# A bound on outstanding embedding gathers in the GpSimd queue of the DLRM tower kernel

A Trainium2 kernel in raw Bass, reviewed for correctness before it was run.

## The reference

~~~python
import numpy as np
import jax
import jax.numpy as jnp
def _softmax(x, axis=-1):
    return jax.nn.softmax(x, axis=axis)
def _gelu(x):
    return jax.nn.gelu(x, approximate=True)
def _silu(x):
    return jax.nn.silu(x)
def _sigmoid(x):
    return jax.nn.sigmoid(x)
def _layernorm(x, axis=-1, eps=1e-05):
    m = jnp.mean(x, axis=axis, keepdims=True)
    v = jnp.var(x, axis=axis, keepdims=True)
    return (x - m) / jnp.sqrt(v + eps)
def _scatter_add(tgt, idx, src, axis=0):
    return tgt.at[idx].add(src)
def _segment_sum(src, seg, n):
    return jax.ops.segment_sum(src, seg, n)
kernel_name = 'mk_dlrm_tower_d1_rec_r8_e07e4a'
def setup_inputs(seed: int=0):
    np.random.seed(seed)
    _w = jnp.asarray
    def _rec_inputs():
        import jax
        import jax.numpy as jnp
        _tk = jax.random.key(seed)
        dense_ctx = jax.random.normal(jax.random.fold_in(_tk, 190), (512, 16), jnp.float32)
        ids = jnp.stack([jax.random.randint(jax.random.fold_in(_tk, 200 + f), (512,), 0, v, jnp.int32) for f, v in enumerate([1250, 12500, 1250, 1250, 1000, 1000, 1000, 12500, 12500, 125000, 1000, 1250, 12500, 12500, 1000, 1250, 12500, 1250, 1000, 1250, 12500, 12500, 1000, 1000, 1000, 1250, 1250])], axis=1)
        tbl_0 = 0.05 * jax.random.normal(jax.random.fold_in(_tk, 500 + 0), (1250, 128), jnp.float32)
        tbl_1 = 0.05 * jax.random.normal(jax.random.fold_in(_tk, 500 + 1), (12500, 128), jnp.float32)
        tbl_2 = 0.05 * jax.random.normal(jax.random.fold_in(_tk, 500 + 2), (1250, 128), jnp.float32)
        tbl_3 = 0.05 * jax.random.normal(jax.random.fold_in(_tk, 500 + 3), (1250, 128), jnp.float32)
        tbl_4 = 0.05 * jax.random.normal(jax.random.fold_in(_tk, 500 + 4), (1000, 128), jnp.float32)
        tbl_5 = 0.05 * jax.random.normal(jax.random.fold_in(_tk, 500 + 5), (1000, 128), jnp.float32)
        tbl_6 = 0.05 * jax.random.normal(jax.random.fold_in(_tk, 500 + 6), (1000, 128), jnp.float32)
        tbl_7 = 0.05 * jax.random.normal(jax.random.fold_in(_tk, 500 + 7), (12500, 128), jnp.float32)
        tbl_8 = 0.05 * jax.random.normal(jax.random.fold_in(_tk, 500 + 8), (12500, 128), jnp.float32)
        tbl_9 = 0.05 * jax.random.normal(jax.random.fold_in(_tk, 500 + 9), (125000, 128), jnp.float32)
        tbl_10 = 0.05 * jax.random.normal(jax.random.fold_in(_tk, 500 + 10), (1000, 128), jnp.float32)
        tbl_11 = 0.05 * jax.random.normal(jax.random.fold_in(_tk, 500 + 11), (1250, 128), jnp.float32)
        tbl_12 = 0.05 * jax.random.normal(jax.random.fold_in(_tk, 500 + 12), (12500, 128), jnp.float32)
        tbl_13 = 0.05 * jax.random.normal(jax.random.fold_in(_tk, 500 + 13), (12500, 128), jnp.float32)
        tbl_14 = 0.05 * jax.random.normal(jax.random.fold_in(_tk, 500 + 14), (1000, 128), jnp.float32)
        tbl_15 = 0.05 * jax.random.normal(jax.random.fold_in(_tk, 500 + 15), (1250, 128), jnp.float32)
        tbl_16 = 0.05 * jax.random.normal(jax.random.fold_in(_tk, 500 + 16), (12500, 128), jnp.float32)
        tbl_17 = 0.05 * jax.random.normal(jax.random.fold_in(_tk, 500 + 17), (1250, 128), jnp.float32)
        tbl_18 = 0.05 * jax.random.normal(jax.random.fold_in(_tk, 500 + 18), (1000, 128), jnp.float32)
        tbl_19 = 0.05 * jax.random.normal(jax.random.fold_in(_tk, 500 + 19), (1250, 128), jnp.float32)
        tbl_20 = 0.05 * jax.random.normal(jax.random.fold_in(_tk, 500 + 20), (12500, 128), jnp.float32)
        tbl_21 = 0.05 * jax.random.normal(jax.random.fold_in(_tk, 500 + 21), (12500, 128), jnp.float32)
        tbl_22 = 0.05 * jax.random.normal(jax.random.fold_in(_tk, 500 + 22), (1000, 128), jnp.float32)
        tbl_23 = 0.05 * jax.random.normal(jax.random.fold_in(_tk, 500 + 23), (1000, 128), jnp.float32)
        tbl_24 = 0.05 * jax.random.normal(jax.random.fold_in(_tk, 500 + 24), (1000, 128), jnp.float32)
        tbl_25 = 0.05 * jax.random.normal(jax.random.fold_in(_tk, 500 + 25), (1250, 128), jnp.float32)
        tbl_26 = 0.05 * jax.random.normal(jax.random.fold_in(_tk, 500 + 26), (1250, 128), jnp.float32)
        _rk = jax.random.fold_in(_tk, 7)
        W_top1 = 0.0521996 * jax.random.normal(jax.random.fold_in(_tk, 801), (367, 512), jnp.float32)
        W_top2 = 0.0441942 * jax.random.normal(jax.random.fold_in(_tk, 802), (512, 256), jnp.float32)
        W_top3 = 0.0625 * jax.random.normal(jax.random.fold_in(_tk, 803), (256, 1), jnp.float32)
        b_top1 = jnp.zeros((512,), jnp.float32)
        b_top2 = jnp.zeros((256,), jnp.float32)
        return (dense_ctx, ids, tbl_0, tbl_1, tbl_2, tbl_3, tbl_4, tbl_5, tbl_6, tbl_7, tbl_8, tbl_9, tbl_10, tbl_11, tbl_12, tbl_13, tbl_14, tbl_15, tbl_16, tbl_17, tbl_18, tbl_19, tbl_20, tbl_21, tbl_22, tbl_23, tbl_24, tbl_25, tbl_26, W_top1, b_top1, W_top2, b_top2, W_top3)
    dense_ctx, ids, tbl_0, tbl_1, tbl_2, tbl_3, tbl_4, tbl_5, tbl_6, tbl_7, tbl_8, tbl_9, tbl_10, tbl_11, tbl_12, tbl_13, tbl_14, tbl_15, tbl_16, tbl_17, tbl_18, tbl_19, tbl_20, tbl_21, tbl_22, tbl_23, tbl_24, tbl_25, tbl_26, W_top1, b_top1, W_top2, b_top2, W_top3 = _rec_inputs()
    def _L0_rec_setup():
        import jax, jax.numpy as jnp
        import numpy as np
        key = jax.random.key(seed)
        B, F, D = (2048, 27, 128)
        inputs = jax.random.normal(key, (B, F, D), dtype=jnp.float32)
        return {'inputs': inputs, 'num_feas': F}
    _L0_rec_all = _L0_rec_setup()
    _L0_rec_in = {k: v for k, v in _L0_rec_all.items() if k in ()}
    del _L0_rec_all
    return {'dense_ctx': dense_ctx, 'ids': ids, 'tbl_0': tbl_0, 'tbl_1': tbl_1, 'tbl_2': tbl_2, 'tbl_3': tbl_3, 'tbl_4': tbl_4, 'tbl_5': tbl_5, 'tbl_6': tbl_6, 'tbl_7': tbl_7, 'tbl_8': tbl_8, 'tbl_9': tbl_9, 'tbl_10': tbl_10, 'tbl_11': tbl_11, 'tbl_12': tbl_12, 'tbl_13': tbl_13, 'tbl_14': tbl_14, 'tbl_15': tbl_15, 'tbl_16': tbl_16, 'tbl_17': tbl_17, 'tbl_18': tbl_18, 'tbl_19': tbl_19, 'tbl_20': tbl_20, 'tbl_21': tbl_21, 'tbl_22': tbl_22, 'tbl_23': tbl_23, 'tbl_24': tbl_24, 'tbl_25': tbl_25, 'tbl_26': tbl_26, 'W_top1': W_top1, 'b_top1': b_top1, 'W_top2': W_top2, 'b_top2': b_top2, 'W_top3': W_top3}
def reference(dense_ctx, ids, tbl_0, tbl_1, tbl_2, tbl_3, tbl_4, tbl_5, tbl_6, tbl_7, tbl_8, tbl_9, tbl_10, tbl_11, tbl_12, tbl_13, tbl_14, tbl_15, tbl_16, tbl_17, tbl_18, tbl_19, tbl_20, tbl_21, tbl_22, tbl_23, tbl_24, tbl_25, tbl_26, W_top1, b_top1, W_top2, b_top2, W_top3):
    import jax
    import jax.numpy as jnp
    def _L0_rec_ref(inputs, num_feas):
        import jax, jax.numpy as jnp
        import numpy as np
        dot_products = jnp.einsum('bnd,bmd->bnm', inputs, inputs)
        r, c = np.tril_indices(num_feas, k=-1)
        flat_interactions = dot_products[:, c, r]
        return flat_interactions
    e = jnp.stack([tbl_0[ids[:, 0]], tbl_1[ids[:, 1]], tbl_2[ids[:, 2]], tbl_3[ids[:, 3]], tbl_4[ids[:, 4]], tbl_5[ids[:, 5]], tbl_6[ids[:, 6]], tbl_7[ids[:, 7]], tbl_8[ids[:, 8]], tbl_9[ids[:, 9]], tbl_10[ids[:, 10]], tbl_11[ids[:, 11]], tbl_12[ids[:, 12]], tbl_13[ids[:, 13]], tbl_14[ids[:, 14]], tbl_15[ids[:, 15]], tbl_16[ids[:, 16]], tbl_17[ids[:, 17]], tbl_18[ids[:, 18]], tbl_19[ids[:, 19]], tbl_20[ids[:, 20]], tbl_21[ids[:, 21]], tbl_22[ids[:, 22]], tbl_23[ids[:, 23]], tbl_24[ids[:, 24]], tbl_25[ids[:, 25]], tbl_26[ids[:, 26]]], axis=1)
    z = _L0_rec_ref(e, 27)
    z = z.reshape(z.shape[0], -1)
    h = jnp.concatenate([z, dense_ctx], axis=1)
    h = jnp.maximum(h @ W_top1 + b_top1, 0.0)
    h = jnp.maximum(h @ W_top2 + b_top2, 0.0)
    y = h @ W_top3
    return y
_drawn_inputs = setup_inputs
def setup_inputs(seed=0):
    import zlib
    import numpy as np
    out = dict(_drawn_inputs(seed))
    spreads = {'b_top1': (0.0, 0.1), 'b_top2': (0.0, 0.1)}
    factors = {}
    for name, (base, spread) in spreads.items():
        noise = np.random.default_rng([zlib.crc32(name.encode()), seed]).standard_normal(out[name].shape)
        drawn = base * np.exp(spread * noise) if base else spread * noise
        out[name] = jnp.asarray(drawn.astype(out[name].dtype))
    for name, factor in factors.items():
        out[name] = (out[name] * factor).astype(out[name].dtype)
    return out
~~~

## The kernel before

This version passed the check below.

~~~python
import numpy as np
import concourse.bass as bass
from concourse import mybir
from contextlib import ExitStack
B = 512
F = 27
D = 128
ND = 16
H1, H2 = 512, 256
P = 128
T = B // P
SLOT = 32
GS = P // SLOT
GROUPS = P // GS
UNIT = 8
GB = 3
HS = 2
HM = HS * SLOT
HN = HS * F
UNITS = GROUPS // UNIT
BANK = 512
HALF = (F - 1) // 2
MERGED = HALF + 1
TURNED = HALF * SLOT
ROWS = HALF * F + HALF
KC = 3
KL = ROWS - (KC - 1) * P
assert 0 < KL and KL + ND <= P
CR = 125
CA = CR // 16 * 16
ROWS_OH = {4: 1000, 5: 1000, 6: 1000, 0: 1250, 10: 1000, 14: 1000, 18: 1000, 2: 1250, 22: 1000, 23: 1000, 24: 1000}
ONEHOT = list(ROWS_OH)
X = len(ONEHOT)
CHS = [r // CR for r in ROWS_OH.values()]
CHM = max(CHS)
KINDS = sorted(set(CHS))
ACT_CS = [1 if ch == KINDS[0] else 2 for ch in CHS]
DVE_CS = [ch - a for ch, a in zip(CHS, ACT_CS)]
NT = 4
GATHERED = [f for f in range(F) if f not in ONEHOT]
NG = len(GATHERED)
ORDER = ONEHOT + GATHERED
TRANS = 4
TG = [(a, min(a + TRANS, NG)) for a in range(0, NG, TRANS)]
NTG = len(TG)
EB = 3
MC = H1 // P
MC2 = H2 // P
WARM = 11
TURN_BUSY = 2
BETWEEN = [0, 1, 1, 0, 1, 1, 1, 1, 1, 1, 1]
EARLY_TR = sum(BETWEEN)
assert len(BETWEEN) == X
def fill_order():
    groups = [("tr", t, g) for t in range(T) for g in range(NTG)]
    order = []
    for n in range(X):
        order.append(("oh", n))
        order += groups[:BETWEEN[n]]
        groups = groups[BETWEEN[n]:]
    return order + groups
def tower(nc, ids, ids_t, dense_t, tbls, w1, w2, cols, pick, y):
    fp32, i32 = mybir.dt.float32, mybir.dt.int32
    ALU = mybir.AluOpType
    ACT = mybir.ActivationFunctionType
    FILLS = fill_order()
    FILL_NO = {w: i for i, w in enumerate(FILLS)}
    EARLY = FILLS[:X + EARLY_TR]
    def bank(i):
        return i % 4 if i < len(EARLY) else i % 2
    def before(i):
        return next((j for j in range(i - 1, -1, -1) if bank(j) == bank(i)), None)
    def taker(i):
        return "act" if i < len(EARLY) or i % 2 else "dve"
    def taken_of(i):
        return sum(taker(j) == taker(i) for j in range(i + 1))
    with ExitStack() as ctx:
        def sb(name, shape, dt=fp32):
            return ctx.enter_context(nc.sbuf_tensor(name, shape, dt))
        def pb(name, shape):
            return ctx.enter_context(nc.psum_tensor(name, shape, fp32))
        def sem(name):
            return ctx.enter_context(nc.semaphore(name))
        ids_sb = sb("ids_sb", [P, T, F], i32)
        ids_bc = sb("ids_bc", [P, NT, B], i32)
        table = sb("table", [CR, NT, CHM * D])
        onehot = sb("onehot", [CR, 2, CHM, B])
        row_int = sb("row_int", [P, len(KINDS), CHM], i32)
        row_nos = sb("row_nos", [P, len(KINDS), CHM])
        emb = sb("emb", [P, EB, NG, D])
        embT = sb("embT", [P, T, P, SLOT])
        ident = sb("ident", [P, P])
        prod = sb("prod", [P, 2, GROUPS, MERGED])
        pairs = sb("pairs", [P, 2, TURNED])
        pairsT = sb("pairsT", [P, T, KC, P])
        pick_sb = sb("pick_sb", [P, 3, MERGED], i32)
        w1_sb = sb("w1_sb", [P, KC, H1])
        w2_sb = sb("w2_sb", [P, MC, H2])
        cols_sb = sb("cols_sb", [P, MC + 2 * MC2])
        b1_sb = cols_sb[:, 0:MC]
        b2_sb = cols_sb[:, MC:MC + MC2]
        w3_sb = cols_sb[:, MC + MC2:MC + 2 * MC2]
        h1 = sb("h1", [P, MC, P])
        h2 = sb("h2", [P, MC2, P])
        y_sb = sb("y_sb", [1, B])
        fill = pb("fill", [P, 4, BANK])
        gram = [pb(f"gram{i}", [P, BANK]) for i in range(GB)]
        gram = [g[:, 0:UNIT * HN].rearrange("p (g j) -> p g j", j=HN) for g in gram]
        layer = [fill[:, 2 + i, :] for i in range(2)]
        sums3 = pb("sums3", [1, P])[:]
        ids_in = sem("ids_in")
        idsbc_in = [sem(f"idsbc_in{n}") for n in range(X)]
        table_in = [sem(f"table_in{n}") for n in range(X)]
        w_in = sem("w_in")
        gathered = [[sem(f"gathered{t}_{g}") for g in range(NTG)] for t in range(T)]
        row_made = sem("row_made")
        row_ready = sem("row_ready")
        ident_zero = sem("ident_zero")
        ident_ready = sem("ident_ready")
        zeros_ready = sem("zeros_ready")
        onehot_v = sem("onehot_v")
        distance_ready = sem("distance_ready")
        onehot_a = sem("onehot_a")
        filled = sem("filled")
        taken_v = sem("taken_v")
        taken_a = sem("taken_a")
        gram_ready = sem("gram_ready")
        prod_a = sem("prod_a")
        merged = sem("merged")
        columns_ready = sem("columns_ready")
        pairs_ready = sem("pairs_ready")
        turned = sem("turned")
        pairsT_a = sem("pairsT_a")
        pairsT_v = sem("pairsT_v")
        layer1_ready = sem("layer1_ready")
        h1_a = sem("h1_a")
        h1_v = sem("h1_v")
        layer2_ready = sem("layer2_ready")
        h2_a = sem("h2_a")
        h2_v = sem("h2_v")
        layer3_ready = sem("layer3_ready")
        y_ready = sem("y_ready")
        y_out = sem("y_out")
        block = ctx.enter_context(nc.Block())
        @block.sync
        def _(sp):
            def load_onehot(n):
                f = ONEHOT[n]
                if n >= NT:
                    sp.wait_ge(filled, FILL_NO[("oh", n - NT)] + 1)
                sp.dma_start(ids_bc[:, n % NT, :], ids_t[f:f + 1, :].broadcast_to([P, B])).then_inc(idsbc_in[n], 16)
                rows = tbls[f].rearrange("(p c) d -> p (c d)", c=CHS[n])
                size = CHS[n] * D
                sp.dma_start(table[0:CA, n % NT, 0:size], rows[0:CA]).then_inc(table_in[n], 16)
                sp.dma_start(table[CA:CR, n % NT, 0:size], rows[CA:CR]).then_inc(table_in[n], 16)
            sp.dma_start(ids_sb[:], ids.rearrange("(t p) f -> p t f", p=P)).then_inc(ids_in, 16)
            for n in range(NT):
                load_onehot(n)
            sp.dma_start(w1_sb[:], w1).then_inc(w_in, 16)
            sp.dma_start(w2_sb[:], w2.rearrange("(c p) n -> p c n", p=P)).then_inc(w_in, 16)
            sp.dma_start(cols_sb[:], cols).then_inc(w_in, 16)
            sp.dma_start(pick_sb[:], pick).then_inc(w_in, 16)
            sp.dma_start(pairsT[KL:KL + ND, :, KC - 1, :], dense_t.rearrange("n (t b) -> n t b", t=T)).then_inc(w_in, 16)
            for n in range(NT, X):
                load_onehot(n)
            sp.wait_ge(y_ready, T)
            sp.dma_start(y, y_sb[:, :]).then_inc(y_out, 16)
            sp.wait_ge(y_out, 16)
        @block.gpsimd
        def _(pool):
            for k, ch in enumerate(KINDS):
                nc.gpsimd.iota(row_int[:, k, :], pattern=[[1, CHM]], base=0, channel_multiplier=ch).then_inc(row_made, 1)
            nc.gpsimd.memset(ident[:], 0.0).then_inc(ident_zero, 1)
            pool.wait_ge(ident_zero, 1)
            nc.gpsimd.affine_select(out=ident[:], in_=ident[:], compare_op=ALU.not_equal, fill=1.0, base=0,
                                    pattern=[[-1, P]], channel_multiplier=1).then_inc(ident_ready, 1)
            pool.wait_ge(ids_in, 16)
            for t in range(T):
                for g, (a, e) in enumerate(TG):
                    if t >= EB:
                        pool.wait_ge(filled, FILL_NO[("tr", t - EB, g)] + 1)
                    for n in range(a, e):
                        f = GATHERED[n]
                        nc.gpsimd.indirect_dma_start(
                            out=emb[:, t % EB, n, :], out_offset=None, in_=tbls[f],
                            in_offset=bass.IndirectOffsetOnAxis(ap=ids_sb[:, t, f:f + 1], axis=0),
                        ).then_inc(gathered[t][g], 16)
        def row_no(n, c):
            k = KINDS.index(CHS[n])
            return row_nos[0:CR, k, c:c + 1]
        def take_fill(eng, copy, taken, what):
            i = FILL_NO[what]
            eng.wait_ge(filled, i + 1)
            if what[0] == "oh":
                copy(embT[:, :, :, what[1]].rearrange("p t b -> p (t b)"), fill[:, bank(i), :]).then_inc(taken, 1)
            else:
                _, t, g = what
                a, e = TG[g]
                copy(embT[:, t, :, X + a:X + e],
                     fill[:, bank(i), 0:(e - a) * P].rearrange("p (n b) -> p b n", b=P)).then_inc(taken, 1)
        @block.vector
        def _(dve):
            def make_onehot(n):
                if n >= 2:
                    dve.wait_ge(filled, FILL_NO[("oh", n - 2)] + 1)
                dve.wait_ge(idsbc_in[n], 16)
                for c in range(DVE_CS[n]):
                    nc.vector.tensor_scalar(onehot[:, n % 2, c, :], ids_bc[0:CR, n % NT, :], row_no(n, c),
                                            None, ALU.is_equal).then_inc(onehot_v, 1)
            def take_transposes(*groups):
                for t, g in groups:
                    if taker(FILL_NO[("tr", t, g)]) == "dve":
                        take_fill(dve, nc.vector.tensor_copy, taken_v, ("tr", t, g))
            def take_products(t, u):
                i = t * UNITS + u
                dve.wait_ge(prod_a, i + 1)
                for k, col in enumerate((HALF, F, F + HALF)):
                    if k > 0:
                        dve.wait_ge(merged, 3 * i + k)
                    nc.vector.copy_predicated(prod[:, t % 2, u * UNIT:(u + 1) * UNIT, :],
                                              pick_sb[:, k, :].unsqueeze(1).broadcast_to([P, UNIT, MERGED]),
                                              gram[i % GB][:, :, col:col + MERGED]).then_inc(merged, 1)
            def turn(t):
                dve.wait_ge(merged, 3 * UNITS * (t + 1))
                if t >= 2:
                    dve.wait_ge(turned, t - 1)
                by_column = prod[:, t % 2, :, :].rearrange("p g c -> p c g")
                nc.vector.transpose(pairs[:, t % 2, :].rearrange("p (i c) -> p c i", c=HALF),
                                    by_column[:, 0:HALF, :]).then_inc(columns_ready, 1)
                dve.wait_ge(columns_ready, t + 1)
                nc.vector.transpose(pairs[:, t % 2, HALF * F:HALF * F + SLOT],
                                    by_column[:, HALF, :]).then_inc(pairs_ready, 1)
            def take_turned(t):
                dve.wait_ge(turned, t + 1)
                nc.vector.tensor_copy(pairsT[0:KL, t, KC - 1, :], layer[1][0:KL, 0:P]).then_inc(pairsT_v, 1)
            def take_layer1(t):
                dve.wait_ge(layer1_ready, 2 * t + 2)
                if t > 0:
                    dve.wait_ge(layer2_ready, 2 * t)
                for m in (2, 3):
                    nc.vector.tensor_scalar(h1[:, m, :], layer[1][:, (m - 2) * P:(m - 1) * P], b1_sb[:, m:m + 1],
                                            0.0, ALU.add, ALU.max).then_inc(h1_v, 1)
            def take_layer2(t):
                dve.wait_ge(layer2_ready, 2 * t + 2)
                if t > 0:
                    dve.wait_ge(layer3_ready, t)
                nc.vector.tensor_scalar(h2[:, 1, :], layer[1][:, 0:P], b2_sb[:, 1:2], 0.0, ALU.add,
                                        ALU.max).then_inc(h2_v, 1)
            def take_layer3(t):
                dve.wait_ge(layer3_ready, t + 1)
                nc.vector.tensor_copy(y_sb[:, t * P:(t + 1) * P].rearrange("o (g s) -> o s g", s=GS),
                                      sums3.rearrange("o (s g) -> o s g", s=GS)).then_inc(y_ready, 1)
            nc.vector.memset(embT[:, :, :, F:SLOT].rearrange("p t b s -> p (t b) s"), 0.0).then_inc(zeros_ready, 1)
            dve.wait_ge(row_made, len(KINDS))
            nc.vector.tensor_copy(row_nos[:], row_int[:]).then_inc(row_ready, 1)
            dve.wait_ge(row_ready, 1)
            for n in range(X):
                make_onehot(n)
            dve.wait_ge(w_in, 80)
            dve.wait_ge(zeros_ready, 1)
            for u in range(UNITS):
                take_products(0, u)
            turn(0)
            for u in range(UNITS):
                take_products(1, u)
            turn(1)
            take_turned(0)
            take_layer1(0)
            take_transposes((2, 1))
            take_layer2(0)
            take_transposes((2, 2))
            take_turned(1)
            take_layer3(0)
            take_layer1(1)
            take_transposes((2, 3))
            take_layer2(1)
            take_layer3(1)
            for u in range(UNITS):
                take_products(2, u)
            turn(2)
            take_transposes((3, 0))
            take_turned(2)
            take_transposes((3, 1))
            take_layer1(2)
            take_transposes((3, 2))
            take_layer2(2)
            take_layer3(2)
            take_transposes((3, 3))
            for u in range(UNITS):
                take_products(3, u)
            turn(3)
            take_turned(3)
            take_layer1(3)
            take_layer2(3)
            take_layer3(3)
        @block.scalar
        def _(act):
            def take_transposes(*groups):
                for t, g in groups:
                    if taker(FILL_NO[("tr", t, g)]) == "act":
                        take_fill(act, nc.scalar.copy, taken_a, ("tr", t, g))
            def take_products(t, u):
                i = t * UNITS + u
                act.wait_ge(gram_ready, i + 1)
                if t >= 2 and u == 0:
                    act.wait_ge(pairs_ready, t - 1)
                nc.scalar.copy(prod[:, t % 2, u * UNIT:(u + 1) * UNIT, :],
                               gram[i % GB][:, :, 0:MERGED]).then_inc(prod_a, 1)
            def take_turned(t):
                act.wait_ge(turned, t + 1)
                nc.scalar.copy(pairsT[:, t, 0:2, :],
                               layer[0][:, 0:2 * P].rearrange("p (k b) -> p k b", k=2)).then_inc(pairsT_a, 1)
            def take_layer1(t):
                act.wait_ge(layer1_ready, 2 * t + 1)
                if t > 0:
                    act.wait_ge(layer2_ready, 2 * t)
                for m in (0, 1):
                    nc.scalar.activation(h1[:, m, :], layer[0][:, m * P:(m + 1) * P], ACT.Relu,
                                         bias=b1_sb[:, m:m + 1]).then_inc(h1_a, 1)
            def take_layer2(t):
                act.wait_ge(layer2_ready, 2 * t + 1)
                if t > 0:
                    act.wait_ge(layer3_ready, t)
                nc.scalar.activation(h2[:, 0, :], layer[0][:, 0:P], ACT.Relu, bias=b2_sb[:, 0:1]).then_inc(h2_a, 1)
            def onehot_chunk(n):
                if n >= 2:
                    act.wait_ge(filled, FILL_NO[("oh", n - 2)] + 1)
                act.wait_ge(idsbc_in[n], 16)
                for c in range(DVE_CS[n], CHS[n]):
                    nc.scalar.activation(onehot[:, n % 2, c, :], ids_bc[0:CR, n % NT, :], ACT.Abs, bias=row_no(n, c),
                                         scale=-1.0).then_inc(distance_ready, 1)
                for c in range(DVE_CS[n], CHS[n]):
                    act.wait_ge(distance_ready, sum(ACT_CS[:n]) + c - DVE_CS[n] + 1)
                    chunk = onehot[:, n % 2, c, :]
                    nc.scalar.activation(chunk, chunk, ACT.Relu, bias=1.0, scale=-1.0).then_inc(onehot_a, 1)
            act.wait_ge(row_ready, 1)
            onehot_chunk(0)
            onehot_chunk(1)
            act.wait_ge(zeros_ready, 1)
            for what in EARLY:
                take_fill(act, nc.scalar.copy, taken_a, what)
                if what[0] == "oh" and what[1] + 2 < X:
                    onehot_chunk(what[1] + 2)
            act.wait_ge(w_in, 80)
            act.wait_ge(zeros_ready, 1)
            for u in range(UNITS):
                take_products(0, u)
            for u in range(UNITS):
                take_products(1, u)
            take_turned(0)
            take_layer1(0)
            take_transposes((2, 1))
            take_layer2(0)
            take_transposes((2, 2))
            take_turned(1)
            take_layer1(1)
            take_transposes((2, 3))
            take_layer2(1)
            for u in range(UNITS):
                take_products(2, u)
            take_transposes((3, 0))
            take_turned(2)
            take_transposes((3, 1))
            take_layer1(2)
            take_transposes((3, 2))
            take_layer2(2)
            take_transposes((3, 3))
            for u in range(UNITS):
                take_products(3, u)
            take_turned(3)
            take_layer1(3)
            take_layer2(3)
        @block.tensor
        def _(pe):
            def bank_free(i):
                j = before(i)
                if j is not None:
                    pe.wait_ge(taken_v if taker(j) == "dve" else taken_a, taken_of(j))
            def one_hot(n):
                i = FILL_NO[("oh", n)]
                bank_free(i)
                ch = CHS[n]
                pe.wait_ge(table_in[n], 32)
                for c in range(ch):
                    if c >= DVE_CS[n]:
                        pe.wait_ge(onehot_a, sum(ACT_CS[:n]) + c - DVE_CS[n] + 1)
                    else:
                        pe.wait_ge(onehot_v, sum(DVE_CS[:n]) + c + 1)
                    last = nc.tensor.matmul(fill[:, bank(i), :], table[:, n % NT, c * D:(c + 1) * D],
                                            onehot[:, n % 2, c, :], start=(c == 0), stop=(c == ch - 1))
                last.then_inc(filled, 1)
            def transposes(t, g):
                i = FILL_NO[("tr", t, g)]
                bank_free(i)
                a, e = TG[g]
                pe.wait_ge(gathered[t][g], 16 * (e - a))
                for n in range(a, e):
                    last = nc.tensor.transpose(fill[:, bank(i), (n - a) * P:(n - a + 1) * P], emb[:, t % EB, n, :],
                                               ident[:])
                last.then_inc(filled, 1)
            def products(t, u):
                i = t * UNITS + u
                if u == 0:
                    last_fill = max(FILL_NO[("tr", t, NTG - 1)], FILL_NO[("oh", X - 1)])
                    for j in (last_fill - 1, last_fill):
                        pe.wait_ge(taken_v if taker(j) == "dve" else taken_a, taken_of(j))
                if i >= GB:
                    pe.wait_ge(merged, 3 * (i - GB + 1))
                for g in range(UNIT):
                    for h in range(GS // HS):
                        b = (u * UNIT + g) * GS + HS * h
                        pair = embT[:, t, b:b + HS, :]
                        last = nc.tensor.matmul(gram[i % GB][HM * h:HM * (h + 1), g, :],
                                                pair.rearrange("p b s -> p (b s)"), pair[:, :, 0:F],
                                                start=True, stop=True)
                last.then_inc(gram_ready, 1)
            def turn(t):
                pe.wait_ge(pairs_ready, t + 1)
                if t == 0:
                    pe.wait_ge(taken_a, len(EARLY))
                else:
                    pe.wait_ge(h2_a, t)
                    pe.wait_ge(h2_v, t)
                for k in range(KC):
                    rows = KL if k == KC - 1 else P
                    last = nc.tensor.transpose(layer[k // 2][0:rows, k % 2 * P:(k % 2 + 1) * P],
                                               pairs[:, t % 2, k * P:k * P + rows], ident[:])
                last.then_inc(turned, 1)
            def layer1(t, ms):
                pe.wait_ge(pairsT_a, t + 1)
                pe.wait_ge(pairsT_v, t + 1)
                for m in ms:
                    for k in range(KC):
                        rows = KL + ND if k == KC - 1 else P
                        last = nc.tensor.matmul(layer[m // 2][:, m % 2 * P:(m % 2 + 1) * P],
                                                w1_sb[0:rows, k, m * P:(m + 1) * P], pairsT[0:rows, t, k, :],
                                                start=(k == 0), stop=(k == KC - 1))
                last.then_inc(layer1_ready, 1)
            def layer2(t):
                for m2 in range(MC2):
                    if m2 == 1:
                        pe.wait_ge(h1_v, 2 * t + 2)
                    for m in range(MC):
                        pe.wait_ge(h1_a if m < 2 else h1_v, 2 * t + (2 if m2 == 0 and m < 2 else m % 2 + 1))
                        last = nc.tensor.matmul(layer[m2][:, 0:P], w2_sb[:, m, m2 * P:(m2 + 1) * P], h1[:, m, :],
                                                start=(m == 0), stop=(m == MC - 1))
                    last.then_inc(layer2_ready, 1)
            def layer3(t):
                pe.wait_ge(h2_v, t + 1)
                pe.wait_ge(h2_a, t + 1)
                if t > 0:
                    pe.wait_ge(y_ready, t)
                for m2 in range(MC2):
                    last = nc.tensor.matmul(sums3, w3_sb[:, m2:m2 + 1], h2[:, m2, :],
                                            start=(m2 == 0), stop=(m2 == MC2 - 1))
                last.then_inc(layer3_ready, 1)
            def keep_busy(b, count):
                for _ in range(count):
                    nc.tensor.matmul(fill[:, b, :].rearrange("p (r c) -> p r c", r=4), ident[:],
                                     ident[:].unsqueeze(1).broadcast_to([P, 4, P]), start=True, stop=True)
            pe.wait_ge(ident_ready, 1)
            keep_busy(3, WARM)
            for what in EARLY:
                if what[0] == "oh":
                    one_hot(what[1])
                else:
                    transposes(what[1], what[2])
            pe.wait_ge(zeros_ready, 1)
            for u in range(UNITS):
                products(0, u)
            for u in range(UNITS):
                products(1, u)
            pe.wait_ge(w_in, 80)
            turn(0)
            layer1(0, (0, 1))
            layer1(0, (2, 3))
            transposes(2, 1)
            layer2(0)
            transposes(2, 2)
            turn(1)
            layer3(0)
            layer1(1, (0, 1))
            layer1(1, (2, 3))
            transposes(2, 3)
            layer2(1)
            layer3(1)
            for u in range(UNITS):
                products(2, u)
            transposes(3, 0)
            turn(2)
            transposes(3, 1)
            layer1(2, (0, 1))
            layer1(2, (2, 3))
            transposes(3, 2)
            layer2(2)
            layer3(2)
            transposes(3, 3)
            for u in range(UNITS):
                products(3, u)
            keep_busy(0, TURN_BUSY)
            turn(3)
            layer1(3, (0, 1))
            layer1(3, (2, 3))
            layer2(3)
            layer3(3)
def kernel(**inputs):
    import concourse.bacc as bacc
    from concourse.bass_utils import run_bass_kernel_spmd as run
    nc = bacc.Bacc("TRN2", target_bir_lowering=False, num_devices=1)
    arrays = {}
    def give(name, a):
        a = np.ascontiguousarray(a)
        arrays[name] = a
        return nc.dram_tensor(name, a.shape, mybir.dt.from_np(a.dtype), kind="ExternalInput").ap()
    w_top1 = np.asarray(inputs["W_top1"])
    w1 = np.zeros((KC * P, H1), w_top1.dtype)
    pick = np.zeros((GS, SLOT, 3, MERGED), np.int32)
    pick[1::HS, :, 1] = 1
    for j in range(F):
        c = j if j < HALF else j - HALF
        for i in ((j + r) % F for r in range(1, HALF + 1)):
            hi, lo = max(ORDER[i], ORDER[j]), min(ORDER[i], ORDER[j])
            w1[HALF * F + i if c == HALF else HALF * i + c] = w_top1[hi * (hi - 1) // 2 + lo]
            pick[0::HS, i, 0, c] = j >= HALF
            pick[1::HS, i, 2, c] = j >= HALF
    w1[ROWS:ROWS + ND] = w_top1[F * (F - 1) // 2:]
    w1 = w1.reshape(KC, P, H1).transpose(1, 0, 2)
    ids = give("ids_dram", inputs["ids"])
    ids_t = give("ids_t_dram", np.asarray(inputs["ids"]).T)
    dense = np.asarray(inputs["dense_ctx"]).T.reshape(ND, T, GROUPS, GS).transpose(0, 1, 3, 2)
    dense_t = give("dense_t_dram", dense.reshape(ND, B))
    tbls = [give(f"tbl_{f}_dram", inputs[f"tbl_{f}"]) for f in range(F)]
    w1 = give("w1_dram", w1)
    w2 = give("w2_dram", inputs["W_top2"])
    columns = [np.asarray(inputs[n]).reshape(-1, P) for n in ("b_top1", "b_top2", "W_top3")]
    cols = give("cols_dram", np.concatenate(columns).T)
    pick = give("pick_dram", pick.reshape(P, 3, MERGED))
    y = nc.dram_tensor("y_dram", (B, 1), mybir.dt.float32, kind="ExternalOutput").ap()
    tower(nc, ids, ids_t, dense_t, tbls, w1, w2, cols, pick, y.rearrange("b o -> o b"))
    r = run(nc, [arrays], core_ids=[0])
    return r.results[0]["y_dram"]
~~~

## The change

The GpSimd block issues 64 indirect gathers, sixteen per batch tile, those of the first three tiles as fast as it can generate descriptors. The change limits how many are outstanding: before gather `n` of a tile is issued, the engine waits for gather `n - AHEAD` of that tile, with `AHEAD = 3`. The existing `gathered[t][g]` semaphores serve as the progress counters. The aim is to let early groups and the one-hot table loads finish sooner instead of sharing the DMA engines with a long backlog.

~~~diff
--- before.py
+++ after.py
@@ -43,8 +43,9 @@
 TRANS = 4
 TG = [(a, min(a + TRANS, NG)) for a in range(0, NG, TRANS)]
 NTG = len(TG)
 EB = 3
+AHEAD = 3
 MC = H1 // P
 MC2 = H2 // P
 WARM = 11
 TURN_BUSY = 2
@@ -179,8 +180,11 @@
                 for g, (a, e) in enumerate(TG):
                     if t >= EB:
                         pool.wait_ge(filled, FILL_NO[("tr", t - EB, g)] + 1)
                     for n in range(a, e):
+                        if n >= AHEAD:
+                            ahead = (n - AHEAD) // TRANS
+                            pool.wait_ge(gathered[t][ahead], 16 * (n - AHEAD - TG[ahead][0] + 1))
                         f = GATHERED[n]
                         nc.gpsimd.indirect_dma_start(
                             out=emb[:, t % EB, n, :], out_offset=None, in_=tbls[f],
                             in_offset=bass.IndirectOffsetOnAxis(ap=ids_sb[:, t, f:f + 1], axis=0),
~~~

## The check

The check is the build for the chip, then a run in the instruction-level simulator with its race detector on. The run must end, and the outputs must be finite and agree with the reference within bounds. The ways it can end:

A. it passes
B. a data race: two accesses to the same memory (SBUF, PSUM or DRAM) that nothing orders, a PSUM bank conflict among them
C. a semaphore race: a wait that different increments can meet, or an increment or clear that is not ordered with a wait and can change what the wait sees
D. deadlock or hang: instructions wait on each other for ever, whether the build finds the cycle, the simulator stops, or the run times out
E. NaN or inf turns up in an output or on the way
F. wrong values: finite, but they differ from the reference by more than the check allows
G. a read of memory that was never written or still holds another tile's data, or an access out of bounds
H. the build refuses the kernel: no space, an operand or instruction that the hardware rules do not allow, or a check of the builder such as low-precision accumulation
I. the chip stops the program with an error

## The review, before the run

**Scope.** Only the GpSimd gather loop changes. `X = 11`, so `NG = 16` and `TG` is (0,4), (4,8), (8,12), (12,16). Each `gathered[t][g]` receives four increments of 16, and there are sixteen such semaphores, none cleared or reused.

**Count of the new waits.** For n = 3..15 the wait is on group `(n - 3) // 4` at `16 * (n - 3 - TG[ahead][0] + 1)`.
- n = 3, 4, 5, 6 wait on group 0 at 16, 32, 48, 64.
- n = 7..10 do the same on group 1, and n = 11..14 on group 2.
- n = 15 waits on group 3 at 16.

The thresholds never exceed 64, and `TG[ahead][0]` is the right base, so the arithmetic is sound.

**Deadlock.** Each wait needs only gathers of lower `n` in the same tile, which the same queue has already issued. The older wait `pool.wait_ge(filled, FILL_NO[("tr", t - EB, g)] + 1)` at t = 3 depends on tile 0's transposes. Those need only tile 0's gathers, already issued, so no cycle appears.

**What each wait means.** This is the place that deserves the least trust: `pool.wait_ge(gathered[t][ahead], ...)` read below the full count.
- At n = 3, gathers 0, 1 and 2 have been issued with nothing between them. All three increment `gathered[t][0]`. The wait for 16 is meant for gather 0, but gather 1 or 2 can meet it, or a mixture of their partial increments.
- At n = 4 the wait for 32 faces four gathers, 0..3, on one semaphore. Any two can meet it.
- At n = 5 the wait for 48 can be met by any three of the four.
- Only n = 6, 10 and 14 wait for 64, which means that all four have landed.

Of 13 waits per tile, 10 are below the full count with more gathers in flight than the count covers. Over four tiles that is 40 ambiguous waits.

Being on one queue does not help. The Trainium skill's page "DMA: Bandwidth & Descriptors" says that DMAs sharing a semaphore in flight can let an intermediate wait pass before the intended one has landed. It advises one semaphore per in-flight slot.

The earlier version waited on a shared DMA semaphore only at its full count. `w_in` is waited on only at 80 (five loads), `table_in[n]` only at 32 (two loads), and `gathered` only at `16 * (e - a)`. The overlapping `ids_bc` loads use a list, `idsbc_in[n]`. The new code is the first to read a DMA semaphore part way while several of its DMAs are open.

**Data ordering.** No memory access relies on the partial waits. The reader of `emb` is PE in `transposes`, after `pe.wait_ge(gathered[t][g], 16 * (e - a))`, which is still the full count. Reuse of `emb[:, t % EB, n, :]` at t = 3 is still ordered by `filled`. An early pass of a partial wait therefore corrupts nothing. The exposure is a semaphore race, not a data race or wrong values.

**Other areas checked and safe.**
- `ids_sb` is still guarded by `pool.wait_ge(ids_in, 16)`.
- The indirect offsets and destinations are untouched.
- PSUM banks, the `filled`/`taken_*` counts and the PE order are untouched.
- Numerics, shapes and first writes of every buffer are the same as in the passing version.
- The build sees no new tile or operand, only extra waits on GpSimd.

**Judgement.** The detector should object at the first ambiguous wait, t = 0, n = 3, value 16. The main way to pass is a simulator that treats same-queue gathers as completing in order, or a detector that ignores waits guarding no data.

Chances: A 0.17, B 0.03, C 0.75, D 0.02, E 0.005, F 0.01, G 0.005, H 0.005, I 0.005.

Forecast: C.

## The result

The version failed with a semaphore race.

~~~text
SemaphoreRace: Pool (I-122) waits for semaphore $124 gathered0_0 >= 16, which can be met by Pool (I-113) (incremented it to 16) and also by Pool (I-119) (incremented it to 48): on hardware the wait may pass after either.
~~~

## The repair

A later version passed the same check. Against the failing version:

~~~diff
--- before.py
+++ after.py
@@ -39,12 +39,12 @@
 NT = 4
 GATHERED = [f for f in range(F) if f not in ONEHOT]
 NG = len(GATHERED)
+assert NG % 2 == 0
 ORDER = ONEHOT + GATHERED
 TRANS = 4
 TG = [(a, min(a + TRANS, NG)) for a in range(0, NG, TRANS)]
 NTG = len(TG)
 EB = 3
-AHEAD = 3
 MC = H1 // P
 MC2 = H2 // P
 WARM = 11
@@ -113,7 +113,7 @@
         idsbc_in = [sem(f"idsbc_in{n}") for n in range(X)]
         table_in = [sem(f"table_in{n}") for n in range(X)]
         w_in = sem("w_in")
-        gathered = [[sem(f"gathered{t}_{g}") for g in range(NTG)] for t in range(T)]
+        gathered = [[sem(f"gathered{t}_{k}") for k in range(NG // 2)] for t in range(T)]
         row_made = sem("row_made")
         row_ready = sem("row_ready")
         ident_zero = sem("ident_zero")
@@ -181,14 +181,14 @@
                     if t >= EB:
                         pool.wait_ge(filled, FILL_NO[("tr", t - EB, g)] + 1)
                     for n in range(a, e):
-                        if n >= AHEAD:
-                            ahead = (n - AHEAD) // TRANS
-                            pool.wait_ge(gathered[t][ahead], 16 * (n - AHEAD - TG[ahead][0] + 1))
+                        if n % 2 == 0 and t * NG + n >= 4:
+                            before = (t * NG + n) // 2 - 2
+                            pool.wait_ge(gathered[before // (NG // 2)][before % (NG // 2)], 32)
                         f = GATHERED[n]
                         nc.gpsimd.indirect_dma_start(
                             out=emb[:, t % EB, n, :], out_offset=None, in_=tbls[f],
                             in_offset=bass.IndirectOffsetOnAxis(ap=ids_sb[:, t, f:f + 1], axis=0),
-                        ).then_inc(gathered[t][g], 16)
+                        ).then_inc(gathered[t][n // 2], 16)
         def row_no(n, c):
             k = KINDS.index(CHS[n])
             return row_nos[0:CR, k, c:c + 1]
@@ -267,8 +267,8 @@
             turn(0)
             for u in range(UNITS):
                 take_products(1, u)
+            take_turned(0)
             turn(1)
-            take_turned(0)
             take_layer1(0)
             take_transposes((2, 1))
             take_layer2(0)
@@ -397,7 +397,8 @@
                 i = FILL_NO[("tr", t, g)]
                 bank_free(i)
                 a, e = TG[g]
-                pe.wait_ge(gathered[t][g], 16 * (e - a))
+                for k in range(a // 2, e // 2):
+                    pe.wait_ge(gathered[t][k], 32)
                 for n in range(a, e):
                     last = nc.tensor.transpose(fill[:, bank(i), (n - a) * P:(n - a + 1) * P], emb[:, t % EB, n, :],
                                                ident[:])
~~~

## Which parts matter

Each of these was run through the same check:

- the repair without its part at lines 42 to 42 (from `ORDER = ONEHOT + GATHERED`) of the failing version: passed the check
- the repair without its part at lines 47 to 47 (from `AHEAD = 3`) of the failing version: passed the check
- only the part of the repair at lines 184 to 186 (from `if n >= AHEAD:`) of the failing version: was refused by the build ("IndexError: list index out of range /   line 543, in kernel: tower(nc, ids, ids_t, dense_t, tbls, w1, w2, cols, pick, y.rearrange("b o -> o b")) /   line 170, in tower: @block.gpsimd")
- only the part of the repair at lines 191 to 191 (from `).then_inc(gathered[t][g], 16)`) of the failing version: was refused by the build ("IndexError: list index out of range /   line 543, in kernel: tower(nc, ids, ids_t, dense_t, tbls, w1, w2, cols, pick, y.rearrange("b o -> o b")) /   line 170, in tower: @block.gpsimd")
- only the part of the repair at lines 270 to 400 (from `turn(1)`) of the failing version: was refused by the build ("IndexError: list index out of range /   line 544, in kernel: tower(nc, ids, ids_t, dense_t, tbls, w1, w2, cols, pick, y.rearrange("b o -> o b")) /   line 377, in tower: @block.tensor")
- the repair without its part at lines 116 to 116 (from `gathered = [[sem(f"gathered{t}_{g}") for g in range(NTG)] for t in ran`) of the failing version: was refused by the build ("IndexError: list index out of range /   line 544, in kernel: tower(nc, ids, ids_t, dense_t, tbls, w1, w2, cols, pick, y.rearrange("b o -> o b")) /   line 170, in tower: @block.gpsimd")

## Why

**The fault.** Two things cause it together. In the failing version `.then_inc(gathered[t][g], 16)` puts all four gathers of a group on one semaphore. The new `pool.wait_ge(gathered[t][ahead], 16 * (n - AHEAD - TG[ahead][0] + 1))` reads that semaphore below its full 64 while several of those gathers are open.

**The arithmetic.** The message names `gathered0_0` and the value 16. That fits only t = 0, n = 3: `ahead` is 0 and the threshold is 16 * (3 - 3 - 0 + 1) = 16.

By then gathers 0, 1 and 2 have been issued with no wait between them. Counted in program order they bring the semaphore to 16, 32 and 48. The two counts in the message, 16 by I-113 and 48 by I-119, are therefore the first and third gathers, and I-122 is the wait before the fourth.

No wait orders the completions of the three gathers. A mixture of their partial increments may supply the 16 meant for gather 0. The detector reports the wait as ambiguous: "on hardware the wait may pass after either".

The same pattern recurs at every threshold of 16, 32 or 48, ten times in each tile. Only n = 6, 10 and 14 wait for 64. Only this one report is printed, so the later ones are worked out from the code and not seen.

**What cures it.** Four coupled edits do the work.
- The semaphore list becomes one per pair: `for k in range(NG // 2)`.
- The increment goes to `gathered[t][n // 2]`, so each semaphore receives exactly two increments of 16.
- The Pool wait becomes `pool.wait_ge(gathered[before // (NG // 2)][before % (NG // 2)], 32)`, the full count of a pair. At `t * NG + n` = 4, for example, `before` is 0 and the wait covers gathers 0 and 1.
- PE waits for 32 on each pair of its group: `for k in range(a // 2, e // 2)`.

A value of 32 can be reached only when both gathers of the pair have completed, whichever finishes first. This removes the ambiguity; it does not merely hide it from the checker. It still throttles: after each wait at most two older gathers are open and two more are issued, so four at most. The bound now also carries across tiles.

**What the runs of parts show.** The repair without the `assert NG % 2 == 0`, and the repair without deleting `AHEAD = 3`, both passed, so neither is needed to pass this check.

The Pool wait alone, the new increment alone, the part at lines 270 to 400 alone, and the repair without the new list were all refused with an IndexError. Each mixes indices up to 7 with a list of four semaphores per tile. These refusals show that the other three edits need the new list. They do not measure each edit's own effect on the race.

**What has nothing to do with it.** Moving `take_turned(0)` before `turn(1)` on VectorE touches no `gathered` semaphore. It was run only bundled with the PE waits, so the repair without that move is not run.

**Not settled.** Whether the bound improves the schedule is not shown, since no run reports a time.

## On a chip

On a chip the wait could really pass early: the Trainium skill's page "DMA: Bandwidth & Descriptors" says that two DMAs in flight on one semaphore can fill the count before the intended one has landed. In this kernel the harm would be a looser bound on open gathers and not wrong values, because by the code PE reads `emb` only after the full `16 * (e - a)` and slot reuse is ordered by `filled`.

## The review in hindsight

The review was right, down to the place: "At n = 3, gathers 0, 1 and 2 have been issued with nothing between them. All three increment `gathered[t][0]`." The tool reported that wait, with that value, on tile 0. The deciding step was to list, for each threshold, how many gathers were already open on the same semaphore, and not to stop at the finding that the thresholds never exceed 64. The second was comparing with the older waits on DMA semaphores, which all read a full count. Keeping the race on the semaphore apart from the safe data path chose C over B and F.

One step was closed too loosely. Under deadlock it says that tile 0's transposes "need only tile 0's gathers, already issued". In PE order they also stand behind one-hot matmuls and `bank_free(i)`. Neither waits for a later gather, so the conclusion holds, but those waits should have been named.

## What to carry to other kernels

When a change adds a wait on an existing DMA semaphore, count the DMAs that any engine may have issued on that semaphore before the wait passes. If they can bring it higher than the awaited value, different completions may meet the wait, and issuing them from one queue does not order them. To bound DMAs in flight, give each slot or small batch its own semaphore and wait for its full count, as the repaired version does with pairs and 32. Here the detector reported such a wait although no memory access depends on it.
